# A change to a kernel

A Trainium2 kernel in raw Bass. Each change is traced through the code before it is run; then its result is given, and at the end why.

## The inputs

From the reference program:

~~~python
kernel_name = 'mk_seq_preln_d1_jaxref_r2_5c68e9'
_drawn_inputs = setup_inputs
def setup_inputs(seed: int=0):
    np.random.seed(seed)
    _w = jnp.asarray
    def _L0_attn_setup():
        import jax, jax.numpy as jnp
        import numpy as np
        import math
        B, N, E, D = (4, 4096, 512, 64)
        key = jax.random.key(seed)
        kx, kq, kk, kv, ko = jax.random.split(key, 5)
        x = jax.random.normal(kx, (B, N, E), dtype=jnp.float32)
        wq = jnp.sign(jax.random.normal(kq, (D, E), dtype=jnp.float32)) / math.sqrt(E)
        wk = jnp.sign(jax.random.normal(kk, (D, E), dtype=jnp.float32)) / math.sqrt(E)
        wv = jnp.sign(jax.random.normal(kv, (D, E), dtype=jnp.float32)) / math.sqrt(E)
        wo = jnp.sign(jax.random.normal(ko, (E, D), dtype=jnp.float32)) / math.sqrt(D)
        return {'x': x, 'wq': wq, 'wk': wk, 'wv': wv, 'wo': wo}
    _L0_attn_in = _L0_attn_setup()
    def _L0_ffn_setup():
        import jax, jax.numpy as jnp
        import numpy as np
        EPS = 1e-06
        SINKHORN_ITERS = 8
        def _sinkhorn(logits, num_iters=SINKHORN_ITERS, eps=EPS):
            t = jnp.log(jnp.clip(logits, eps, None))
            for _ in range(num_iters):
                t = t - jax.nn.logsumexp(t, axis=-2, keepdims=True)
                t = t - jax.nn.logsumexp(t, axis=-1, keepdims=True)
            return jnp.exp(t)
        key = jax.random.key(seed)
        k1, k2, k3 = jax.random.split(key, 3)
        b, n, d, e, h = (4, 2048, 512, 8, 1)
        x = jax.random.normal(k1, (b, n, d), dtype=jnp.float32)
        gate_w = jax.random.normal(k2, (h, d, e), dtype=jnp.float32) * d ** (-0.5)
        experts = jax.random.normal(k3, (e, d, d), dtype=jnp.float32) * d ** (-0.5)
        return {'x': x, 'gate_w': gate_w, 'experts': experts}
    _L0_ffn_in = _L0_ffn_setup()
    _d = {'L0_attn_x': _L0_attn_in['x'], 'L0_attn_wq': _L0_attn_in['wq'], 'L0_attn_wk': _L0_attn_in['wk'], 'L0_attn_wv': _L0_attn_in['wv'], 'L0_attn_wo': _L0_attn_in['wo'], 'L0_ffn_gate_w': _L0_ffn_in['gate_w'], 'L0_ffn_experts': _L0_ffn_in['experts']}
    _x0 = _d['L0_attn_x']
    _d['L0_attn_x'] = jax.random.normal(jax.random.fold_in(jax.random.key(seed), 1), (8, 4096, 512), dtype=_x0.dtype)
    del _x0
    return _d
def setup_inputs(seed=0):
    import zlib
    import numpy as np
    out = dict(_drawn_inputs(seed))
    spreads = {}
    factors = {'L0_ffn_gate_w': 32.529, 'L0_ffn_experts': 31.91}
    for name, (base, spread) in spreads.items():
        noise = np.random.default_rng([zlib.crc32(name.encode()), seed]).standard_normal(out[name].shape)
        drawn = base * np.exp(spread * noise) if base else spread * noise
        out[name] = jnp.asarray(drawn.astype(out[name].dtype))
    for name, factor in factors.items():
        out[name] = (out[name] * factor).astype(out[name].dtype)
    return out
~~~

## The kernel

This version passes the check below. Parts that the changes do not touch are left out, as marked.

~~~python
from contextlib import ExitStack
def linear_attention_moe_kernel(nc, x, wq, wk, wv, wo, gate_w, experts, out):
    import concourse.bass as bass
    from concourse import mybir
    F32, F16, I32 = mybir.dt.float32, mybir.dt.float16, mybir.dt.int32
    ALU, ACT, AX = mybir.AluOpType, mybir.ActivationFunctionType, mybir.AxisListType
    P = 128
    B, N, E = x.shape
    D = wq.shape[0]
    X = experts.shape[0]
    CH = E // P
    TB = N // P
    K = B * TB
    GT = 4
    GB = TB // GT
    NG = B * GB
    RING = GB + 4
    CAP = N // X
    LN_EPS, CLIP_EPS, ITERS = 1e-5, 1e-6, 8
    OUT_SCALE = (3.0 / D) ** 0.5
    SY, SW, SQ, SGATE, SLOG, SX = 64.0, 256.0, 64.0, 16.0, 1.0 / 16, 16.0
    NC = 3 * D + X
    RB = 6
    AHEAD = 8
    TILES = -(-(K + X) // (RB * AHEAD)) * RB * AHEAD
    TABLE = TILES + AHEAD
    WIN = CAP // P + 1
    WX = WIN * X
    HT = TB // 2
    ROUNDS, SB = ITERS, 4
    BITS, BB = 30, 6
    SLOPE = 4.0
    NA = HT * P // 2
    EMPTY = float(1 << 20)
    ctx = ExitStack()
    with ctx:
        def sb(name, shape, dt):
            return ctx.enter_context(nc.sbuf_tensor(name, shape, dt))
        def pb(name, shape, dt):
            return ctx.enter_context(nc.psum_tensor(name, shape, dt))
        def sem(name):
            return ctx.enter_context(nc.semaphore(name))
        big = sb("big", [P, RING * GT * E], F32)
        xr = big[:, :].rearrange("p (l t e) -> p l t e", l=RING, t=GT)
        HE = X * CH * E // 2
# ... lines 46 to 77 left out
        rstd = sb("rstd", [P, GT], F32)
        rs = sb("rs", [P, 2, GT], F32)
        nm = sb("nm", [P, GT], F32)
        nmr = sb("nmr", [P, 2, GT], F32)
        mhalf = sb("mhalf", [P, GT], F32)
        eps_s = sb("eps_s", [P, 1], F32)
        LG = max(K + TB, (2 * P + 6 * WX) * HT // (4 * X) + 1)
        lg = sb("lg", [P, LG, 2 * X], F32)
        bank = [pb(f"bank{i}", [P, 512], F32) for i in range(8)]
        p_xT, p_qkv, p_out, p_en, p_qT = bank[0:2], bank[2:4], bank[4:6], bank[6], bank[7]
        p_qT16 = p_qT[:, 0:P // 2].bitcast(F16)
        sd = big[:, 2 * GT * E:]
        wall = sd[0:D, 0:3 * E].rearrange("p (m e) -> p m e", m=3)
# ... lines 91 to 94 left out
        BX, KX = B * X, K * X
# ... lines 96 to 105 left out
        m_max = sb("m_max", [P, K], F16)
        pos_i = sb("pos_i", [P, K], I32)
        lo_i = sb("lo_i", [P, K], I32)
        hi_i = sb("hi_i", [P, K], I32)
        lo16 = sb("lo16", [P, K], F16)
        hi16 = sb("hi16", [P, K], F16)
        tok_a = sb("tok_a", [P, B], F32)
        tok_b = sb("tok_b", [P, TB], F16)
        part = sb("part", [P, BX], F32)
        inv = sb("inv", [P, BX], F32)
        pair = sb("pair", [P, P], F16)
        pair_a = sb("pair_a", [P, P], F16)
        quarter = sb("quarter", [P, 1], F16)
        cnt_a = sb("cnt_a", [P, 1], F16)
# ... lines 120 to 143 left out
        before = sb("before", [P, P], F32)
# ... lines 145 to 152 left out
        iota_t = sb("iota_t", [P, TABLE], F16)
        iota_l = squares[:, :, :].rearrange("p i e -> p (i e)")[:, 0:P * HT].rearrange("p (l t) -> p l t", l=P)
        iota_c = sb("iota_c", [P, WX, HT], F16)
        mask_a = sb("mask_a", [P, X], F32)
        mask_b = sb("mask_b", [P, X], F32)
# ... lines 158 to 160 left out
        scale_s = sb("scale_s", [P, 1], F32)
        sel = sb("sel", [P, X * B], F32)
        dest = sb("dest", [P, B], F32)
        et_f = sb("et_f", [P, 2, TABLE], F32)
        et_c = sb("et_c", [P, TABLE], F32)
        et_i = sb("et_i", [P, TABLE], I32)
        empty = sb("empty", [P, TABLE], F32)
        table = sb("table", [P, TABLE], I32)
        lg16 = lg[:, :, :].rearrange("p k j -> p (k j)").bitcast(F16)
        oh_l = lg16[:, 0:2 * P * HT].rearrange("p (h l t) -> p h l t", h=2, l=P)
        oh_w = lg16[:, 2 * P * HT:2 * P * HT + 4 * WX * HT].rearrange("p (h q c t) -> p h q c t", h=2, q=2, c=WX)
        eq_w = lg16[:, 2 * P * HT + 4 * WX * HT:2 * P * HT + 6 * WX * HT].rearrange("p (h c t) -> p h c t", h=2, c=WX)
        win_list = sb("win_list", [P, B, P], F16)
        oh_t = work_c[:, 0:B * TABLE // 2].bitcast(F16).rearrange("p (b n) -> p b n", b=B)
        idx_g = sb("idx_g", [P, AHEAD], I32)
        idx_s = sb("idx_s", [P, GT], I32)
        x_v = x.rearrange("b (p g t) e -> b g p t e", p=P, t=GT)
        o_v = out.rearrange("b (p g t) e -> b g p t e", p=P, t=GT)
        s_w = sem("weights_loaded")
        s_const = sem("constants_made")
# ... lines 181 to 211 left out
        s_ep = sem("expert_rest_products_done")
        s_eh = sem("experts_high_part_done")
        s_el = sem("experts_rest_done")
# ... lines 215 to 222 left out
        s_gc = sem("gates_copied")
        s_cnt = sem("count_parts_done")
        s_cnta = sem("sign_sums_done")
        s_cand = sem("candidates_done")
        s_tot = sem("count_done")
        s_eq = sem("window_one_hots_done")
        s_ea = sem("window_one_hots_scaled")
        s_oh = sem("one_hots_done")
        s_list = sem("one_hots_summed")
        s_wl = sem("window_list_copied")
        s_place = sem("places_done")
        s_et = sem("experts_of_tiles_chain")
        s_dest = sem("places_of_windows_done")
        s_tab = sem("table_summed")
        s_table = sem("table_done")
# ... lines 238 to 251 left out
        s_idx = sem("indices_copied")
        class Chain:
            def __init__(self, eng, sem):
                self.eng, self.sem, self.n = eng, sem, 0
            def __call__(self, ins, rounds=0):
                self.n += 1
                ins.then_inc(self.sem, 1)
                self.eng.wait_ge(self.sem, rounds + self.n)
                self.eng.nop(nofuse=True)
        def by_tile(a):
            return a.rearrange("p (b t j) -> p b t j", b=B, j=X)
        def to_tiles(a):
            return a.rearrange("p (b j) -> p b j", b=B).unsqueeze(2).to_broadcast([P, B, TB, X])
# ... lines 265 to 272 left out
            def load(L, i):
                sp.dma_start(xr[:, L % RING], x_v[L // GB, L % GB]).then_inc(s_ld[i], 16)
            def store(L, i):
                sp.wait_ge(s_x1, L * GT + GT + 2)
                sp.nop(nofuse=True)
                sp.dma_start(o_v[L // GB, L % GB], xr[:, L % RING]).then_inc(s_st[i], 16)
                sp.wait_ge(s_sq, L * GT + GT * 2)
                sp.nop(nofuse=True)
# ... lines 281 to 314 left out
        def _(pool):
            count = [0]
            def link(ins):
                count[0] += 1
                ins.then_inc(s_pool, 1)
                pool.wait_ge(s_pool, count[0])
# ... lines 321 to 326 left out
            for m, v in ((ident, 1.0), (ident16, 1.0), (nid16, -1.0 / SX)):
                pool.affine_select(out=m[:, :], in_=m[:, :], compare_op=ALU.not_equal, fill=v, base=0,
                                   pattern=[[-1, P]], channel_multiplier=1).then_inc(s_const, 1)
            def rstd_of_group(L, h, first=False):
                pool.wait_ge(s_mv, (L + 1) * GT)
# ... lines 332 to 336 left out
                nc.gpsimd.tensor_scalar(vpe[:, :], mv[:, h, :, 1], LN_EPS, SY ** -2, ALU.add, ALU.mult).then_inc(s_pool, 1)
                nc.gpsimd.tensor_scalar(nm[:, :], mv[:, h, :, 0], -1.0, None, ALU.mult).then_inc(s_pool, 1)
                pool.wait_ge(s_pool, L * 3 + (count[0] + 2))
                pool.nop(nofuse=True)
# ... lines 341 to 343 left out
                nc.gpsimd.tensor_tensor(nmr[:, h], nm[:, :], rs[:, h], ALU.mult).then_inc(s_rs, 1)
                nc.gpsimd.tensor_tensor(sd0[:, bass.ts(L, GT)], vpe[:, :], rs[:, h], ALU.mult).then_inc(s_sd, 1)
            def rstd1_of_group(M):
                pool.wait_ge(s_sq, (M + 2) * GT)
                pool.wait_ge(s_r1, M + 1)
                pool.nop(nofuse=True)
                nc.gpsimd.tensor_scalar(vpe1[:, :], ssq1[:, :], 1.0 / E, LN_EPS, ALU.mult, ALU.add).then_inc(s_pool1, 1)
                pool.wait_ge(s_pool1, M + 1)
                pool.nop(nofuse=True)
                nc.gpsimd.tensor_tensor(r1[:, bass.ts(M, GT)], vpe1[:, :], mhalf[:, :], ALU.pow).then_inc(s_r1, 1)
            nc.gpsimd.memset(one1[:, :], 1.0)
            nc.gpsimd.memset(eps_s[:, :], LN_EPS * SY ** -2)
            nc.gpsimd.memset(ones1[:, :], 1.0)
            I = dict(allow_small_or_imprecise_dtypes=True)
            nc.gpsimd.iota(win_x[:, :], [[P * WIN, X]], base=0, channel_multiplier=0, **I)
            nc.gpsimd.iota(iota_t[:, :], [[1, TABLE]], base=0, channel_multiplier=0, **I)
            nc.gpsimd.iota(iota_c[:, :, :], [[1, WX], [0, HT]], base=0, channel_multiplier=0, **I)
            nc.gpsimd.iota(tok_a[:, :], [[P, B]], base=0, channel_multiplier=1, **I)
            nc.gpsimd.iota(tok_b[:, :], [[1, TB]], base=1, channel_multiplier=0, **I)
            nc.gpsimd.iota(win_f[:, :], [[-WIN, X]], base=0, channel_multiplier=1, **I)
            for r in range(BITS):
                nc.gpsimd.memset(bits_f[:, r:r + 1], float(1 << (BITS - 1 - r)))
                nc.gpsimd.memset(bits_2f[:, r:r + 1], float((1 << (BITS - 1 - r)) | (1 << (BITS - 1 - r)) // 2))
            nc.gpsimd.memset(bits_f[:, BITS:BITS + 1], 0.0)
            nc.gpsimd.memset(mask_a[:, :], 1.0)
# ... lines 369 to 380 left out
            pool.affine_select(out=pair[:, :], in_=pair[:, :], compare_op=ALU.not_equal, fill=SLOPE, base=0,
                               pattern=[[-1, P]], channel_multiplier=1).then_inc(s_const2, 1)
            pool.wait_ge(s_const2, 2)
            for q, m in enumerate((mask_a, mask_b)):
                pool.affine_select(out=m[:, :], in_=m[:, :], compare_op=ALU.is_ge, fill=0.0, base=q * WX + WIN - 1,
                                   pattern=[[WIN, X]], channel_multiplier=-1)
            pool.affine_select(out=pair[:, :], in_=pair[:, :], compare_op=ALU.not_equal, fill=SLOPE, base=BX,
                               pattern=[[-1, P]], channel_multiplier=1).then_inc(s_const2, 1)
            pool.wait_ge(s_const2, 3)
            pool.affine_select(out=pair[:, :], in_=pair[:, :], compare_op=ALU.not_equal, fill=SLOPE, base=-BX,
                               pattern=[[-1, P]], channel_multiplier=1).then_inc(s_const2, 1)
            pool.sem_inc(s_r1, 1)
            rstd_of_group(0, 0, True)
# ... lines 394 to 402 left out
            with pool.Fori(NG - GB, NG) as M:
                rstd1_of_group(M)
            nc.gpsimd.iota(iota_l, [[1, P], [0, HT]], base=0, channel_multiplier=0, **I).then_inc(s_const2, 1)
            pool.wait_ge(s_el, X * CH)
            nc.gpsimd.memset(big[:, half:half + (AHEAD + 4) * E], 0.0).then_inc(s_zero, 1)
            nc.gpsimd.memset(idx_s[:, :], int(EMPTY)).then_inc(s_zero, 1)
            pool.wait_ge(s_zero, 2)
            pool.wait_ge(s_place, 1)
            nc.gpsimd.memset(et_f[:, 0], 0.0).then_inc(s_et, 1)
            for j in range(1, X):
                nc.gpsimd.tensor_scalar(et_c[:, :], iota_t[:, :], start[:, j:j + 1], None, ALU.is_ge).then_inc(s_et, 1)
                pool.wait_ge(s_et, 2 * j)
                nc.gpsimd.tensor_tensor(et_f[:, j % 2], et_f[:, (j + 1) % 2], et_c[:, :], ALU.add).then_inc(s_et, 1)
                pool.wait_ge(s_et, 2 * j + 1)
            nc.gpsimd.tensor_copy(et_i[:, :], et_f[:, (X - 1) % 2]).then_inc(s_table, 1)
            for b in range(B):
                ins = nc.gpsimd.tensor_scalar(oh_t[:, b], iota_t[:, :], dest[:, b:b + 1], scale_s[:, :],
                                              ALU.is_equal, ALU.mult)
            ins.then_inc(s_dest, 1)
            rows = out.rearrange("b n e -> (b n) e")
            def scatter(i):
                pool.indirect_dma_start(rows, bass.IndirectOffsetOnAxis(ap=idx_s[:, i:i + 1], axis=0), yo[:, i], None,
                                        bounds_check=B * N - 1, oob_is_err=False).then_inc(s_sc[i], 16)
            for i in range(4):
                scatter(i)
            for i in range(2):
                pool.wait_ge(s_st[i], NG // 2 * 16)
            pool.wait_ge(s_table, 3)
            nq = pool.value_load(nq_i[0:1, 0:1], min_val=1, max_val=TILES // 4)
            def gather(j):
                pool.indirect_dma_start(xg[:, j], None, rows,
                                        bass.IndirectOffsetOnAxis(ap=idx_g[:, j:j + 1], axis=0),
                                        bounds_check=B * N - 1, oob_is_err=False).then_inc(s_ga[j], 16)
            pool.wait_ge(s_idx, 1)
            for j in range(AHEAD):
                gather(j)
            with pool.Fori(0, TILES // (AHEAD * RB)) as block_of_rounds:
                with pool.If(block_of_rounds * (2 * RB) < nq):
                    with pool.Fori(0, RB) as r_in_block:
                        r = block_of_rounds * RB + r_in_block
                        for h in range(2):
                            with pool.If(r * 2 + h < nq):
                                for i in range(4):
                                    n = r * AHEAD + h * 4 + i
                                    pool.wait_ge(s_fin, n + 3)
                                    pool.nop(nofuse=True)
                                    pool.wait_ge(s_idx, n + 2)
                                    pool.nop(nofuse=True)
                                    scatter(i)
# ... lines 452 to 465 left out
        def _(act):
            for h in range(2):
# ... lines 468 to 471 left out
                ins.then_inc(s_setup_a, 1)
            nc.scalar.activation(w_hi[:, :, 3 * D:NC], gw, ACT.Copy, scale=SGATE).then_inc(s_setup_a, 1)
            act.wait_ge(s_setup_pe, 3)
            nc.scalar.activation(woT[:, 0:E], bank[2][:, :], ACT.Copy).then_inc(s_setup_a, 1)
            act.wait_ge(s_setup_pe, 5)
            nc.scalar.activation(woT[:, E:E + X], bank[4][:, 0:X], ACT.Copy).then_inc(s_setup_a, 1)
            def energy(step):
                act.wait_ge(s_g, step)
                nc.scalar.activation(g_hi[:, 0:E], p_out[0][:, :], ACT.Copy, scale=OUT_SCALE / (SQ * SQ))
                nc.scalar.activation(g_hi[:, E:E + X], p_out[1][:, 0:X], ACT.Copy,
                                     scale=OUT_SCALE * SLOG / (SQ * SQ)).then_inc(s_gh, 1)
            def y(n, L, i, h):
                if i == 0:
                    act.wait_ge(s_rs, L + 1)
                    act.nop(nofuse=True)
                nc.scalar.activation(y0[:, i], xr[:, L % RING, i], ACT.Identity, bias=nmr[:, h, i:i + 1],
                                     scale=rs[:, h, i:i + 1]).then_inc(s_y, 1)
            def high(n, i):
                act.wait_ge(s_T, n + 1)
                nc.scalar.activation(y_hi[:, i], p_xT[i % 2][:, :], ACT.Copy).then_inc(s_hi, 1)
            def body(L, h, a1, a2, first=False):
                k = L * GT
                M = L - GB
                m = M * GT
                def square(i):
                    if a2:
                        if i == 0:
                            act.wait_ge(s_r1, M + 1)
                        act.wait_ge(s_nm1, M * 2 + i // 2 + 1)
                        act.nop(nofuse=True)
                        nc.scalar.activation(squares[:, i], xr[:, M % RING, i], ACT.Square, bias=nmean1[:, i:i + 1],
                                             accum_out=ssq1[:, i:i + 1]).then_inc(s_sq, 1)
                def qkv_high(i):
                    act.wait_ge(s_qkv, k + i + 1)
                    nc.scalar.activation(qkv[:, i, :, 0, :], p_qkv[i % 2][:, 0:3 * D].rearrange("p (m d) -> p m d", m=3),
                                         ACT.Copy, scale=SQ / (SY * SW)).then_inc(s_qh, 1)
                def copy_qT(i):
                    act.wait_ge(s_qt, k + i + 1)
                    act.nop(nofuse=True)
                    nc.scalar.activation(qT[:, L % RING, i], p_qT16, ACT.Copy).then_inc(s_qc, 1)
# ... lines 512 to 544 left out
            def expert_high(j):
                act.wait_ge(s_ex[j % 4], 16 * (j // 4 + 1))
                nc.scalar.activation(e_hi[:, j], e_f[:, j % 4], ACT.Copy, scale=SX).then_inc(s_eh, 1)
            def expert_rest(j):
                for c in range(CH):
                    act.wait_ge(s_ep, j * CH + c + 1)
                    nc.scalar.activation(e_lo[:, j, c], bank[6 + c % 2][:, :], ACT.Copy, scale=SX).then_inc(s_el, 1)
            expert_high(0)
            expert_high(1)
# ... lines 554 to 563 left out
            for q in range(4):
                act.wait_ge(s_gt, q + 1)
                w = HT * P // 4
                nc.scalar.activation(gT[:, q * w:(q + 1) * w], bank[1 + q][0:2 * BX, 0:w], ACT.Copy).then_inc(s_gc, 1)
            act.wait_ge(s_gc, 4)
            junk_a = qT_w[0:2 * BX, KX:KX + NA // 2].bitcast(F16)
            with act.Fori(0, BITS // BB) as r:
                for i in range(BB):
                    act.wait_ge(s_cand, r * BB + i + 1)
                    act.nop(nofuse=True)
                    with nc.allow_low_precision(reason="a sum of at most 1024 signs is exact in float16"):
                        nc.scalar.activation(junk_a, gT[:, 0:NA], ACT.Sign, bias=cand[0:2 * BX].bitcast(F32), scale=-1.0,
                                             accum_out=cnt_a[0:2 * BX]).then_inc(s_cnta, 1)
            expert_rest(X - 1)
            with act.Fori(0, B) as b:
                for h in range(2):
                    act.wait_ge(s_eq, b * 2 + h + 1)
                    act.wait_ge(s_list, b * 2 + h + 1)
                    act.nop(nofuse=True)
                    nc.scalar.activation(oh_w[:, h, 0], eq_w[:, h], ACT.Copy, scale=tok_a[:, bass.ds(b, 1)]).then_inc(s_ea, 1)
                act.wait_ge(s_list, b * 2 + 4)
                act.nop(nofuse=True)
                nc.scalar.activation(win_list[0:2 * WX, bass.ds(b, 1)], bank[1][0:2 * WX, 0:P], ACT.Copy).then_inc(s_wl, 1)
            act.wait_ge(s_table, 3)
            nq = act.value_load(nq_i[0:1, 0:1], min_val=1, max_val=TILES // 4)
            def row_high(i, n):
                act.wait_ge(s_fT, n + 1)
                nc.scalar.activation(y_hi[:, i], p_xT[i % 2][:, :], ACT.Copy).then_inc(s_fhi, 1)
            def row_sd(i, n):
                act.wait_ge(s_fmv, n + 1)
                act.nop(nofuse=True)
                nc.scalar.activation(vpe[:, i:i + 1], mv[:, 0, i, 1:2], ACT.Sqrt, bias=eps_s[:, :],
                                     scale=SY ** -2).then_inc(s_fsd, 1)
            def row_y(i, j, n):
                act.wait_ge(s_frs, n + 1)
                act.nop(nofuse=True)
                nc.scalar.activation(y0[:, i], xg[:, j], ACT.Identity, bias=nmr[:, 0, i:i + 1],
                                     scale=rstd[:, i:i + 1]).then_inc(s_fy, 1)
            nc.scalar.activation(idx_g[:, :], table[:, 0:AHEAD], ACT.Copy).then_inc(s_idx, 1)
            row_sd(0, 0)
            row_sd(1, 1)
            row_y(0, 0, 0)
            row_sd(2, 2)
            row_y(1, 1, 1)
            row_high(0, 0)
# ... lines 609 to 611 left out
            with act.Fori(0, TILES // (AHEAD * RB)) as block_of_rounds:
                with act.If(block_of_rounds * (2 * RB) < nq):
                    with act.Fori(0, RB) as r_in_block:
                        r = block_of_rounds * RB + r_in_block
                        for h in range(2):
                            with act.If(r * 2 + h < nq):
                                for i in range(4):
# ... lines 619 to 626 left out
                                    nc.scalar.activation(idx_g[:, j:j + 1], table[:, bass.ds(n + AHEAD, 1)], ACT.Copy)
                                    nc.scalar.activation(idx_s[:, i:i + 1], table[:, bass.ds(n, 1)], ACT.Copy).then_inc(s_idx, 1)
                            with act.Else():
                                act.nop()
# ... lines 631 to 635 left out
        def _(dve):
# ... lines 637 to 649 left out
            def x_stats(L, i, h):
                nc.vector.bn_stats(stats[:, h, i], xr[:, L % RING, i]).then_inc(s_bn, 1)
            def stats_ready(L, h):
                dve.wait_ge(s_ld[h], (L // 2 + 2) * 16)
                dve.wait_ge(s_rs, L + 1)
                dve.nop(nofuse=True)
            def x_moments(L, h):
                for i in range(GT):
                    dve.wait_ge(s_bn, L * GT + i + 1)
                    dve.nop(nofuse=True)
                    nc.vector.bn_aggr(mv[:, h, i], stats[:, h, i]).then_inc(s_mv, 1)
            def rest(n, i):
                dve.wait_ge(s_hi, n + 1)
                nc.vector.tensor_tensor(y_lo[:, i], p_xT[i % 2][:, :], y_hi[:, i], ALU.subtract).then_inc(s_lo, 1)
            def energy(step):
                dve.wait_ge(s_en, step)
                nc.vector.tensor_copy(en_half[:, :], p_en[:, 0:D]).then_inc(s_half, 1)
                dve.wait_ge(s_half, step)
                nc.vector.tensor_tensor(en[:, :, :], p_en[:, D:2 * D].unsqueeze(1).to_broadcast([P, 2, D]),
                                        en_half[:, :].unsqueeze(1).to_broadcast([P, 2, D]), ALU.add).then_inc(s_ec, 1)
            def g_rest(step):
                dve.wait_ge(s_gh, step)
                nc.vector.scalar_tensor_tensor(g_lo[:, 0:E], p_out[0][:, :], OUT_SCALE / (SQ * SQ), g_hi[:, 0:E],
                                               ALU.mult, ALU.subtract)
                nc.vector.scalar_tensor_tensor(g_lo[:, E:E + X], p_out[1][:, 0:X], OUT_SCALE * SLOG / (SQ * SQ),
                                               g_hi[:, E:E + X], ALU.mult, ALU.subtract).then_inc(s_gl, 1)
            def body(L, h, a1, a2, first=False):
                k = L * GT
                M = L - GB
                m = M * GT
                def qkv_rest(i):
                    if a1:
                        dve.wait_ge(s_qh, k + i + 1)
                        nc.vector.scalar_tensor_tensor(
                            qkv[:, i, :, 1, :], p_qkv[i % 2][:, 0:3 * D].rearrange("p (m d) -> p m d", m=3),
                            SQ / (SY * SW), qkv[:, i, :, 0, :], ALU.mult, ALU.subtract)
                        w = slice(0, 2 * X if a2 else X)
                    else:
                        dve.wait_ge(s_qkv, k + i + 1)
                        dve.nop(nofuse=True)
                        w = slice(X, 2 * X)
                    nc.vector.tensor_copy(lg[:, k + i, w], p_qkv[i % 2][:, 3 * D + w.start:3 * D + w.stop]).then_inc(s_ql, 1)
                def add(i):
                    if a2:
                        dve.wait_ge(s_sq, m + i + 1)
                        dve.nop(nofuse=True)
                        dve.wait_ge(s_o, m + i + 1)
                        nc.vector.scalar_tensor_tensor(xr[:, M % RING, i], p_out[i % 2][:, :], 1.0 / SQ,
                                                       xr[:, M % RING, i], ALU.mult, ALU.add,
                                                       accum_out=sum1[:, i:i + 1]).then_inc(s_x1, 1)
                def means(i):
                    if a2:
                        dve.wait_ge(s_x1, m + i + 3)
                        nc.vector.tensor_scalar(nmean1[:, i - 1:i + 1], sum1[:, i - 1:i + 1], -1.0 / E, None,
                                                ALU.mult).then_inc(s_nm1, 1)
# ... lines 705 to 749 left out
            V = nc.vector
            A, Bw, Cw = work_a[:, :], work_b, work_c
            G = gates[:, :]
            def tiles(a):
                return a.rearrange("p (k j) -> p k j", j=X)
            def rows_(a):
                return a.unsqueeze(2).to_broadcast([P, K, X])
            def by_expert(a):
                return a.rearrange("p (b j t) -> p b j t", b=B, j=X)
            def sums(a):
                return V.tensor_reduce(part[:, :].rearrange("p (b j) -> p b j", b=B), by_expert(a), AX.X, ALU.add)
# ... lines 761 to 790 left out
            chain(V.tensor_scalar(pair_a[:, :], pair[:, :], -0.5, None, ALU.mult))
            V.tensor_copy(cand[:, :], bits_i[:, 0:1]).then_inc(s_cand, 1)
            chain(V.tensor_tensor(mask[:, :], mask_a[:, :], mask_b[:, :], ALU.add))
            chain(V.scalar_tensor_tensor(win_f[:, :], mask_b[:, :], -float(WX), win_f[:, :], ALU.mult, ALU.add))
            chain(V.tensor_tensor(win_f[:, :], win_f[:, :], mask[:, :], ALU.mult))
            chain(V.tensor_reduce(win_s[:, :], win_f[:, :], AX.X, ALU.add))
            chain(V.scalar_tensor_tensor(mask_b[:, :], mask_a[:, :], float(TB), mask_b[:, :], ALU.mult, ALU.add))
            chain(V.tensor_reduce(scale_s[:, :], mask_b[:, :], AX.X, ALU.add))
            dve.wait_ge(s_gc, 4)
            with dve.Fori(0, BITS // BB) as r:
                n0 = chain.n
                for i in range(BB):
                    dve.wait_ge(s_cand, r * BB + i + 1)
                    dve.nop(nofuse=True)
# ... lines 805 to 813 left out
                    V.tensor_scalar(c_f, total1, cand_up[0:T2].bitcast(F32), cand_down[0:T2].bitcast(F32),
                                    ALU.min, ALU.max).then_inc(s_cand, 1)
                assert chain.n - n0 == BB
            chain.n += (BITS // BB - 1) * BB
# ... lines 818 to 820 left out
            dve.wait_ge(s_tot, BITS + 1)
            V.tensor_scalar(c_f, total1, succ[0:T2], c_f, ALU.min, ALU.max).then_inc(s_cand, 1)
            dve.wait_ge(s_cand, BITS + 2)
            V.tensor_scalar(junk, gT, c_f, -CAP / 2, ALU.is_gt, ALU.add, accum_out=cnt[0:T2]).then_inc(s_cnt, 1)
            V.tensor_scalar(spread[0:BX, 0], ones1[0:BX, :], c_f[0:BX], None, ALU.mult)
            dve.wait_ge(s_tot, BITS + 2)
            chain(V.tensor_scalar(need1[0:BX], total1[0:BX], -1.0 / SLOPE, None, ALU.mult))
            V.tensor_scalar(spread[0:BX, 1], ones1[0:BX, :], need1[0:BX], None, ALU.mult).then_inc(s_cnt, 1)
            def by_row(a):
                return a.rearrange("p (b t j) -> p b j t", b=B, j=X)
            def rows3(a):
                return a.rearrange("p (b j t) -> p b j t", b=B, j=X)
            def rows2(a):
                return a.rearrange("p (r t) -> p r t", t=TB)
            def of_row(a):
                return a.unsqueeze(2).to_broadcast([P, BX, TB])
            def of_row3(a):
                return a.rearrange("p (b j) -> p b j", b=B).unsqueeze(3).to_broadcast([P, B, X, TB])
            def f16(a):
                b = a.bitcast(F16)
                return b[:, 0:KX], b[:, KX:2 * KX]
            def starts(scan):
                ends = rows2(scan)[:, :, TB - 1]
                V.tensor_copy(prev[:, 1:BX], ends[:, 0:BX - 1])
                chain(V.memset(prev[:, 0:1], 0.0))
                chain(V.tensor_tensor(part[:, :], ends, prev[:, :], ALU.subtract))
                V.engine_nop().then_inc(s_part, 1)
# ... lines 848 to 874 left out
            def xb(a):
                return a[:, :].rearrange("p (j b) -> p j b", j=X)
# ... lines 877 to 885 left out
            chain(V.tensor_scalar(nq_i[:, :], cum[:, X - 1:X], 1.0, 3.0, ALU.max, ALU.add))
            V.tensor_single_scalar(nq_i[:, :], nq_i[:, :], 2, ALU.arith_shift_right).then_inc(s_table, 1)
            chain(V.scalar_tensor_tensor(corr[:, :], start[:, :], float(P), xb(excl)[:, :, 0], ALU.mult, ALU.subtract))
            chain(V.tensor_tensor(xb(base_i), xb(excl), corr[:, :].unsqueeze(2).to_broadcast([P, X, B]), ALU.add))
# ... lines 890 to 897 left out
            chain(V.tensor_reduce(dest[:, :], sel[:, :].rearrange("p (j b) -> p b j", j=X), AX.X, ALU.add))
            V.tensor_scalar(dest[:, :], dest[:, :], win_s[:, :], None, ALU.add).then_inc(s_place, 1)
            places = A
            chain(V.tensor_tensor(rows2(places), rows2(prefix), of_row(lim[:, :]), ALU.add))
# ... lines 902 to 904 left out
            chain(V.tensor_scalar(pos_i[:, :], row[:, :], -1.0, None, ALU.add))
            V.tensor_single_scalar(lo_i[:, :], pos_i[:, :], P - 1, ALU.bitwise_and)
            chain(V.tensor_single_scalar(hi_i[:, :], pos_i[:, :], 7, ALU.arith_shift_right))
            V.tensor_copy(lo16[:, :], lo_i[:, :])
            chain(V.tensor_copy(hi16[:, :], hi_i[:, :]))
            dve.wait_ge(s_const2, 5)
            dve.sem_inc(s_list, 2)
            with dve.Fori(0, B) as b:
                for h in range(2):
                    n0 = chain.n
                    tiles_h = bass.ds((b * 2 + h) * HT, HT)
                    dve.wait_ge(s_list, b * 2 + h + 1)
                    dve.nop(nofuse=True)
                    V.tensor_tensor(eq_w[:, h], iota_c[:, :, :], hi16[:, tiles_h].unsqueeze(1).to_broadcast([P, WX, HT]),
                                    ALU.is_equal).then_inc(s_eq, 1)
                    V.tensor_tensor(oh_l[:, h], iota_l, lo16[:, tiles_h].unsqueeze(1).to_broadcast([P, P, HT]), ALU.is_equal)
                    dve.wait_ge(s_eq, b * 2 + h + 1)
                    V.tensor_tensor(oh_w[:, h, 1], eq_w[:, h], tok_b[:, h * HT:(h + 1) * HT].unsqueeze(1).to_broadcast([P, WX, HT]),
                                    ALU.mult).then_inc(s_oh, 1)
            dve.wait_ge(s_tab, 1)
            chain(V.tensor_scalar(empty[:, :], bank[2][:, 0:TABLE], 0.0, EMPTY + 1.0, ALU.is_equal, ALU.mult))
            V.scalar_tensor_tensor(table[:, :], bank[2][:, 0:TABLE], -1.0, empty[:, :], ALU.add, ALU.add).then_inc(s_table, 1)
            dve.wait_ge(s_table, 3)
            nq = dve.value_load(nq_i[0:1, 0:1], min_val=1, max_val=TILES // 4)
            def row_stats(n, j, r):
                i = j % 4
                dve.wait_ge(s_ga[j], r * 16 + 16)
                dve.nop(nofuse=True)
                V.bn_stats(stats[:, 0, i], xg[:, j]).then_inc(s_fbn, 1)
                dve.wait_ge(s_fbn, n + 1)
                dve.nop(nofuse=True)
                V.bn_aggr(mv[:, 0, i], stats[:, 0, i]).then_inc(s_fmv, 1)
            def row_rstd(n, i):
                dve.wait_ge(s_fsd, n + 1)
                V.reciprocal(rstd[:, i:i + 1], vpe[:, i:i + 1]).then_inc(s_frc, 1)
                dve.wait_ge(s_frc, n + 1)
                V.scalar_tensor_tensor(nmr[:, 0, i:i + 1], mv[:, 0, i, 0:1], -1.0, rstd[:, i:i + 1],
                                       ALU.mult, ALU.mult).then_inc(s_frs, 1)
            def row_rest(i, n):
                dve.wait_ge(s_fhi, n + 1)
                V.tensor_tensor(y_lo[:, i], p_xT[i % 2][:, :], y_hi[:, i], ALU.subtract).then_inc(s_flo, 1)
# ... lines 946 to 977 left out
        def _(pe):
# ... lines 979 to 1004 left out
            def zero_energy(start):
                return nc.tensor.matmul(p_en[:, 0:P], zero16[:, :], zero16[:, :], start=start, stop=not start)
            def g_product(step):
                pe.wait_ge(s_ec, step)
                pe.wait_ge(s_x1, (step - 1) * TB + 2)
                en_w = en[:, :, :].rearrange("p r d -> p (r d)")
                nc.tensor.matmul(p_out[0][:, :], en_w, woT[:, 0:E], start=True, stop=True)
                nc.tensor.matmul(p_out[1][:, 0:X], en_w, woT[:, E:E + X], start=True, stop=True).then_inc(s_g, 1)
            def transpose(n, i):
                pe.wait_ge(s_y, n + 1)
                for c in range(CH):
                    ins = nc.tensor.transpose(p_xT[i % 2][:, c * P:(c + 1) * P], y0[:, i, c * P:(c + 1) * P],
                                              ident[:, :])
                ins.then_inc(s_T, 1)
            def attend(M, i):
                pe.wait_ge(s_x1, M * GT + i + 1)
                pe.nop(nofuse=True)
                for g, start in ((g_hi, True), (g_lo, False)):
                    ins = nc.tensor.matmul(p_out[i % 2][:, :], qT[:, M % RING, i], g[:, 0:E], start=start, stop=not start)
                ins.then_inc(s_o, 1)
            def project(k, i):
                pe.wait_ge(s_ql, k + i + 1)
                pe.nop(nofuse=True)
                pe.wait_ge(s_lo, k + i + 3)
                for c in range(CH):
                    f = slice(c * P, (c + 1) * P)
                    nc.tensor.matmul(p_qkv[i % 2][:, 0:NC], y_hi[:, i, f], w_hi[:, c], start=c == 0, stop=False)
                    nc.tensor.matmul(p_qkv[i % 2][:, 0:NC], y_hi[:, i, f], w_lo[:, c], start=False, stop=False)
                    ins = nc.tensor.matmul(p_qkv[i % 2][:, 0:NC], y_lo[:, i, f], w_hi[:, c], start=False, stop=c == CH - 1)
                return ins
            def body(L, a1, a2, first=False, last=False):
                k = L * GT
                M = L - GB
                def energy_and_qT(i):
                    if a1:
                        pe.wait_ge(s_ql, k + i + 3)
                        pe.wait_ge(s_qc, k + i + 1)
                        nc.tensor.transpose(p_qT16, qkv[:, i, 0].rearrange("p a d -> p (a d)"), ident16[:, :])
                        nc.tensor.matmul(p_en[:, 0:P], qkv[:, i, 2].rearrange("p a d -> p (a d)"),
                                         qkv[:, i, 1].rearrange("p a d -> p (a d)"), start=False,
                                         stop=False).then_inc(s_qt, 1)
# ... lines 1046 to 1093 left out
            def expert_rest(j):
                pe.wait_ge(s_eh, j + 1)
                pe.wait_ge(s_ex[j % 4], 16 * (j // 4 + 1))
                for c in range(CH):
                    if j * CH + c >= 2:
                        pe.wait_ge(s_el, j * CH + c - 1)
                    p_ex = bank[6 + c % 2][:, :]
                    nc.tensor.matmul(p_ex, ident[:, :], e_f[:, j % 4, c], start=True, stop=False)
                    nc.tensor.matmul(p_ex, nid16[:, :], e_hi[:, j, c], start=False, stop=True).then_inc(s_ep, 1)
# ... lines 1103 to 1117 left out
            def half_above(step):
                pe.wait_ge(s_cand, step)
                pe.nop(nofuse=True)
                nc.tensor.matmul(bank[5][0:T2, 0:1], pair[0:T2, 0:T2], quarter[0:T2], start=True, stop=False)
# ... lines 1122 to 1139 left out
            expert_rest(X - 1)
            pe.wait_ge(s_part, ROUNDS + 1)
            nc.tensor.matmul(bank[0][:, 0:BX], before[:, :], part[:, :], start=True, stop=True).then_inc(s_sum, 1)
            pe.wait_ge(s_part, ROUNDS + 2)
            nc.tensor.matmul(bank[0][:, 0:BX], before[:, :], part[:, :], start=True, stop=True)
            nc.tensor.matmul(bank[0][:, BX:2 * BX], ones1[:, :], part[:, :], start=True, stop=True).then_inc(s_sum, 1)
            pe.sem_inc(s_wl, 1)
            with pe.Fori(0, B) as b:
                pe.wait_ge(s_wl, b + 1)
                for h in range(2):
                    pe.wait_ge(s_oh, b * 2 + h + 1)
                    pe.wait_ge(s_ea, b * 2 + h + 1)
                    for t in range(HT):
                        ins = nc.tensor.matmul(bank[1][0:2 * WX, 0:P], oh_w[:, h, :, :, t].rearrange("p q c -> p (q c)"),
                                               oh_l[:, h, :, t], start=h == 0 and t == 0, stop=h == 1 and t == HT - 1)
                    ins.then_inc(s_list, 1)
            pe.wait_ge(s_dest, 1)
            pe.wait_ge(s_wl, B + 1)
            for b in range(B):
                ins = nc.tensor.matmul(bank[2][:, 0:TABLE], win_list[0:2 * WX, b], oh_t[0:2 * WX, b], start=b == 0,
                                       stop=b == B - 1)
            ins.then_inc(s_tab, 1)
            pe.wait_ge(s_table, 3)
            pe.wait_ge(s_el, X * CH)
            nq = pe.value_load(nq_i[0:1, 0:1], min_val=1, max_val=TILES // 4)
            def row_transpose(i, n):
                pe.wait_ge(s_fy, n + 1)
                for c in range(CH):
                    ins = nc.tensor.transpose(p_xT[i % 2][:, c * P:(c + 1) * P], y0[:, i, c * P:(c + 1) * P], ident[:, :])
                ins.then_inc(s_fT, 1)
# ... lines 1170 to 1197 left out
_INS = ["L0_attn_x", "L0_attn_wq", "L0_attn_wk", "L0_attn_wv", "L0_attn_wo", "L0_ffn_gate_w", "L0_ffn_experts"]
def kernel(**inputs):
# ... lines 1200 to 1205 left out
    for name in _INS:
        a = _np.ascontiguousarray(inputs[name])
        arrays[f"in_{name}_dram"] = a
        args.append(nc.dram_tensor(f"in_{name}_dram", a.shape, _mybir.dt.from_np(a.dtype), kind="ExternalInput").ap())
    shape = inputs["L0_attn_x"].shape
    args.append(nc.dram_tensor("out_0_dram", shape, _mybir.dt.float32, kind="ExternalOutput").ap())
# ... lines 1212 to 1215 left out
~~~

## The check

Each version is built for the chip and then run in the instruction-level simulator with its race detector on. The run must end, and the outputs must be finite and agree with the reference within bounds. A version can fail by a data race, a semaphore race, a deadlock, NaN or inf, wrong values, a read of memory that it has not written, or a refusal by the build. The simulator fills memory that was never written with NaN and refuses most reads of bytes that still belong to an earlier tile.

## Change 1, to the kernel above

~~~diff
--- before.py
+++ after.py
@@ -81,7 +81,7 @@
         nmr = sb("nmr", [P, 2, GT], F32)
         mhalf = sb("mhalf", [P, GT], F32)
         eps_s = sb("eps_s", [P, 1], F32)
-        LG = max(K + TB, (2 * P + 6 * WX) * HT // (4 * X) + 1)
+        LG = max(K + TB, (2 * P + 4 * WX) * HT // (4 * X) + 1)
         lg = sb("lg", [P, LG, 2 * X], F32)
         bank = [pb(f"bank{i}", [P, 512], F32) for i in range(8)]
         p_xT, p_qkv, p_out, p_en, p_qT = bank[0:2], bank[2:4], bank[4:6], bank[6], bank[7]
@@ -109,8 +109,8 @@
         hi_i = sb("hi_i", [P, K], I32)
         lo16 = sb("lo16", [P, K], F16)
         hi16 = sb("hi16", [P, K], F16)
-        tok_a = sb("tok_a", [P, B], F32)
-        tok_b = sb("tok_b", [P, TB], F16)
+        tok_i = sb("tok_i", [P, TB], F16)
+        tok_v = sb("tok_v", [P, TB], F16)
         part = sb("part", [P, BX], F32)
         inv = sb("inv", [P, BX], F32)
         pair = sb("pair", [P, P], F16)
@@ -168,9 +168,10 @@
         table = sb("table", [P, TABLE], I32)
         lg16 = lg[:, :, :].rearrange("p k j -> p (k j)").bitcast(F16)
         oh_l = lg16[:, 0:2 * P * HT].rearrange("p (h l t) -> p h l t", h=2, l=P)
-        oh_w = lg16[:, 2 * P * HT:2 * P * HT + 4 * WX * HT].rearrange("p (h q c t) -> p h q c t", h=2, q=2, c=WX)
-        eq_w = lg16[:, 2 * P * HT + 4 * WX * HT:2 * P * HT + 6 * WX * HT].rearrange("p (h c t) -> p h c t", h=2, c=WX)
+        oh_w = lg16[:, 2 * P * HT:2 * P * HT + 2 * WX * HT].rearrange("p (h c t) -> p h c t", h=2, c=WX)
+        eq_w = lg16[:, 2 * P * HT + 2 * WX * HT:2 * P * HT + 4 * WX * HT].rearrange("p (h c t) -> p h c t", h=2, c=WX)
         win_list = sb("win_list", [P, B, P], F16)
+        win_b = sb("win_b", [P, B - 1, P], F16)
         oh_t = work_c[:, 0:B * TABLE // 2].bitcast(F16).rearrange("p (b n) -> p b n", b=B)
         idx_g = sb("idx_g", [P, AHEAD], I32)
         idx_s = sb("idx_s", [P, GT], I32)
@@ -226,7 +227,8 @@
         s_cand = sem("candidates_done")
         s_tot = sem("count_done")
         s_eq = sem("window_one_hots_done")
-        s_ea = sem("window_one_hots_scaled")
+        s_wb = sem("window_batches_done")
+        s_tab8 = sem("first_entries_done")
         s_oh = sem("one_hots_done")
         s_list = sem("one_hots_summed")
         s_wl = sem("window_list_copied")
@@ -358,8 +360,7 @@
             nc.gpsimd.iota(win_x[:, :], [[P * WIN, X]], base=0, channel_multiplier=0, **I)
             nc.gpsimd.iota(iota_t[:, :], [[1, TABLE]], base=0, channel_multiplier=0, **I)
             nc.gpsimd.iota(iota_c[:, :, :], [[1, WX], [0, HT]], base=0, channel_multiplier=0, **I)
-            nc.gpsimd.iota(tok_a[:, :], [[P, B]], base=0, channel_multiplier=1, **I)
-            nc.gpsimd.iota(tok_b[:, :], [[1, TB]], base=1, channel_multiplier=0, **I)
+            nc.gpsimd.iota(tok_i[:, :], [[1, TB]], base=-N // 2, channel_multiplier=TB, **I)
             nc.gpsimd.iota(win_f[:, :], [[-WIN, X]], base=0, channel_multiplier=1, **I)
             for r in range(BITS):
                 nc.gpsimd.memset(bits_f[:, r:r + 1], float(1 << (BITS - 1 - r)))
@@ -416,8 +417,7 @@
                 pool.wait_ge(s_et, 2 * j + 1)
             nc.gpsimd.tensor_copy(et_i[:, :], et_f[:, (X - 1) % 2]).then_inc(s_table, 1)
             for b in range(B):
-                ins = nc.gpsimd.tensor_scalar(oh_t[:, b], iota_t[:, :], dest[:, b:b + 1], scale_s[:, :],
-                                              ALU.is_equal, ALU.mult)
+                ins = nc.gpsimd.tensor_scalar(oh_t[:, b], iota_t[:, :], dest[:, b:b + 1], None, ALU.is_equal)
             ins.then_inc(s_dest, 1)
             rows = out.rearrange("b n e -> (b n) e")
             def scatter(i):
@@ -575,15 +575,11 @@
                         nc.scalar.activation(junk_a, gT[:, 0:NA], ACT.Sign, bias=cand[0:2 * BX].bitcast(F32), scale=-1.0,
                                              accum_out=cnt_a[0:2 * BX]).then_inc(s_cnta, 1)
             expert_rest(X - 1)
-            with act.Fori(0, B) as b:
-                for h in range(2):
-                    act.wait_ge(s_eq, b * 2 + h + 1)
-                    act.wait_ge(s_list, b * 2 + h + 1)
-                    act.nop(nofuse=True)
-                    nc.scalar.activation(oh_w[:, h, 0], eq_w[:, h], ACT.Copy, scale=tok_a[:, bass.ds(b, 1)]).then_inc(s_ea, 1)
-                act.wait_ge(s_list, b * 2 + 4)
-                act.nop(nofuse=True)
-                nc.scalar.activation(win_list[0:2 * WX, bass.ds(b, 1)], bank[1][0:2 * WX, 0:P], ACT.Copy).then_inc(s_wl, 1)
+            for b in range(B):
+                act.wait_ge(s_list, b * 2 + 2)
+                nc.scalar.activation(win_list[0:WX, b], bank[1 + 5 * (b % 2)][0:WX, 0:P], ACT.Copy).then_inc(s_wl, 1)
+            act.wait_ge(s_tab8, 1)
+            nc.scalar.activation(idx_g[:, :], table[:, 0:AHEAD], ACT.Copy).then_inc(s_idx, 1)
             act.wait_ge(s_table, 3)
             nq = act.value_load(nq_i[0:1, 0:1], min_val=1, max_val=TILES // 4)
             def row_high(i, n):
@@ -599,7 +595,6 @@
                 act.nop(nofuse=True)
                 nc.scalar.activation(y0[:, i], xg[:, j], ACT.Identity, bias=nmr[:, 0, i:i + 1],
                                      scale=rstd[:, i:i + 1]).then_inc(s_fy, 1)
-            nc.scalar.activation(idx_g[:, :], table[:, 0:AHEAD], ACT.Copy).then_inc(s_idx, 1)
             row_sd(0, 0)
             row_sd(1, 1)
             row_y(0, 0, 0)
@@ -794,8 +789,7 @@
             chain(V.scalar_tensor_tensor(win_f[:, :], mask_b[:, :], -float(WX), win_f[:, :], ALU.mult, ALU.add))
             chain(V.tensor_tensor(win_f[:, :], win_f[:, :], mask[:, :], ALU.mult))
             chain(V.tensor_reduce(win_s[:, :], win_f[:, :], AX.X, ALU.add))
-            chain(V.scalar_tensor_tensor(mask_b[:, :], mask_a[:, :], float(TB), mask_b[:, :], ALU.mult, ALU.add))
-            chain(V.tensor_reduce(scale_s[:, :], mask_b[:, :], AX.X, ALU.add))
+            chain(V.scalar_tensor_tensor(tok_v[:, :], tok_i[:, :], 0.0, tok_i[:, :], ALU.is_ge, ALU.add))
             dve.wait_ge(s_gc, 4)
             with dve.Fori(0, BITS // BB) as r:
                 n0 = chain.n
@@ -908,22 +902,32 @@
             V.tensor_copy(lo16[:, :], lo_i[:, :])
             chain(V.tensor_copy(hi16[:, :], hi_i[:, :]))
             dve.wait_ge(s_const2, 5)
-            dve.sem_inc(s_list, 2)
-            with dve.Fori(0, B) as b:
+            def batch_of_windows(b):
+                dve.wait_ge(s_wl, b + 1)
+                V.tensor_scalar(win_b[0:WX, b - 1], win_list[0:WX, b], 0.0, float(b * N), ALU.not_equal, ALU.mult).then_inc(s_wb, 1)
+            for b in range(B):
                 for h in range(2):
-                    n0 = chain.n
-                    tiles_h = bass.ds((b * 2 + h) * HT, HT)
-                    dve.wait_ge(s_list, b * 2 + h + 1)
-                    dve.nop(nofuse=True)
+                    tiles_h = slice((b * 2 + h) * HT, (b * 2 + h + 1) * HT)
+                    if b > 0:
+                        dve.wait_ge(s_list, b * 2 + h - 1)
                     V.tensor_tensor(eq_w[:, h], iota_c[:, :, :], hi16[:, tiles_h].unsqueeze(1).to_broadcast([P, WX, HT]),
                                     ALU.is_equal).then_inc(s_eq, 1)
                     V.tensor_tensor(oh_l[:, h], iota_l, lo16[:, tiles_h].unsqueeze(1).to_broadcast([P, P, HT]), ALU.is_equal)
                     dve.wait_ge(s_eq, b * 2 + h + 1)
-                    V.tensor_tensor(oh_w[:, h, 1], eq_w[:, h], tok_b[:, h * HT:(h + 1) * HT].unsqueeze(1).to_broadcast([P, WX, HT]),
+                    V.tensor_tensor(oh_w[:, h], eq_w[:, h], tok_v[:, h * HT:(h + 1) * HT].unsqueeze(1).to_broadcast([P, WX, HT]),
                                     ALU.mult).then_inc(s_oh, 1)
+                if b > 1:
+                    batch_of_windows(b - 1)
+            batch_of_windows(B - 1)
+            def entries(f):
+                v, e = bank[2][:, f], empty[:, f]
+                chain(V.tensor_scalar(e, v, 0.0, EMPTY, ALU.is_equal, ALU.mult))
+                chain(V.scalar_tensor_tensor(e, v, 0.0, e, ALU.is_lt, ALU.add))
+                chain(V.scalar_tensor_tensor(e, v, N / 2 - 1.0, e, ALU.add, ALU.add))
+                return V.tensor_tensor(table[:, f], bank[3][:, f], e, ALU.add)
             dve.wait_ge(s_tab, 1)
-            chain(V.tensor_scalar(empty[:, :], bank[2][:, 0:TABLE], 0.0, EMPTY + 1.0, ALU.is_equal, ALU.mult))
-            V.scalar_tensor_tensor(table[:, :], bank[2][:, 0:TABLE], -1.0, empty[:, :], ALU.add, ALU.add).then_inc(s_table, 1)
+            entries(slice(0, AHEAD)).then_inc(s_tab8, 1)
+            entries(slice(AHEAD, TABLE)).then_inc(s_table, 1)
             dve.wait_ge(s_table, 3)
             nq = dve.value_load(nq_i[0:1, 0:1], min_val=1, max_val=TILES // 4)
             def row_stats(n, j, r):
@@ -1143,21 +1147,28 @@
             pe.wait_ge(s_part, ROUNDS + 2)
             nc.tensor.matmul(bank[0][:, 0:BX], before[:, :], part[:, :], start=True, stop=True)
             nc.tensor.matmul(bank[0][:, BX:2 * BX], ones1[:, :], part[:, :], start=True, stop=True).then_inc(s_sum, 1)
-            pe.sem_inc(s_wl, 1)
-            with pe.Fori(0, B) as b:
+            def table_of_batch(b):
+                if b == 0:
+                    pe.wait_ge(s_dest, 1)
                 pe.wait_ge(s_wl, b + 1)
+                ins = nc.tensor.matmul(bank[2][:, 0:TABLE], win_list[0:WX, b], oh_t[0:WX, b], start=b == 0, stop=b == B - 1)
+                if b > 0:
+                    pe.wait_ge(s_wb, b)
+                    ins = nc.tensor.matmul(bank[3][:, 0:TABLE], win_b[0:WX, b - 1], oh_t[0:WX, b], start=b == 1, stop=b == B - 1)
+                return ins
+            for b in range(B):
+                if b == 1:
+                    pe.wait_ge(s_el, 4 * X)
+                if b > 1:
+                    pe.wait_ge(s_wl, b - 1)
                 for h in range(2):
                     pe.wait_ge(s_oh, b * 2 + h + 1)
-                    pe.wait_ge(s_ea, b * 2 + h + 1)
                     for t in range(HT):
-                        ins = nc.tensor.matmul(bank[1][0:2 * WX, 0:P], oh_w[:, h, :, :, t].rearrange("p q c -> p (q c)"),
-                                               oh_l[:, h, :, t], start=h == 0 and t == 0, stop=h == 1 and t == HT - 1)
+                        ins = nc.tensor.matmul(bank[1 + 5 * (b % 2)][0:WX, 0:P], oh_w[:, h, :, t], oh_l[:, h, :, t],
+                                               start=h == 0 and t == 0, stop=h == 1 and t == HT - 1)
                     ins.then_inc(s_list, 1)
-            pe.wait_ge(s_dest, 1)
-            pe.wait_ge(s_wl, B + 1)
             for b in range(B):
-                ins = nc.tensor.matmul(bank[2][:, 0:TABLE], win_list[0:2 * WX, b], oh_t[0:2 * WX, b], start=b == 0,
-                                       stop=b == B - 1)
+                ins = table_of_batch(b)
             ins.then_inc(s_tab, 1)
             pe.wait_ge(s_table, 3)
             pe.wait_ge(s_el, X * CH)
~~~

### Trace

1. The hunks in order.
 - `LG` shrinks its second term.
 - `tok_a`/`tok_b` become `tok_i`/`tok_v`, both fp16 [128, 32].
 - `oh_w` loses its q dimension, `eq_w` moves, and `win_b` [128, 7, 128] fp16 is new.
 - `s_ea` goes; `s_wb` and `s_tab8` arrive.
 - Pool makes one iota for `tok_i` and drops `scale_s` from `oh_t`.
 - ACT's window loop is unrolled, alternating banks 1 and 6; the `idx_g` copy moves up behind `s_tab8`.
 - DVE makes `tok_v`, unrolls the one-hots, adds `batch_of_windows` and decodes with `entries`.
 - PE drops `sem_inc(s_wl)`, unrolls, and adds bank 3 sums.

2. Sizes. B=8, N=4096, TB=32, K=256, X=8, WIN=5, WX=40, HT=16, CH=4. TILES is ceil(264/48)*48=288 and TABLE=296. The old `LG` is max(288, 249) and the new is max(288, 209), so it stays 288. `lg16` holds 288*16*2=9216 halves. `oh_l` takes 0..4096, `oh_w` 4096..5376, `eq_w` 5376..6656. These are disjoint and inside. SBUF grows by 1792+128-96=1824 bytes per partition. Many allocations are left out, so the total cannot be formed.

3. Is the token encoding exact? `tok_i` = -2048 + 32p + t, from -2048 to 2047, which fp16 holds exactly. `tok_v` adds 1 where it is at least 0, giving -2048..-1 and 1..2048, never zero and still exact. The old value was TB*(p+128b)+t+1, and `x_v` puts token 32p+tile at partition p, so the meaning agrees.

4. Decode in `entries`. For v=-2048: e=0, then 1, then v+2047+1=0. For v=-1: 2047. For v=1: 1+2047+0=2048. For v=2048: 4095. For v=0: 2^20+2047, above `bounds_check=B*N-1`=32767, so it is skipped as before. The last operation adds bank 3, which holds b*4096 for b=1..7 and 0 for batch 0. The largest product constant, 28672, is 7*2^12, exact in fp16. Each list place and table cell receives one nonzero term, as the old single-token sum with offset 1 also required. Values are right.

5. Operand legality. Each `entries` instruction has one PSUM input (`bank[2]` or `bank[3]`) and any other tensor input from SBUF (`empty`). The Trainium skill's PSUM page allows VectorE at most one tensor input from PSUM, so this holds. Outputs go to SBUF. Pool's `tensor_scalar` touches `iota_t`, `dest` and `oh_t`, all SBUF. The matmuls have stationary [128, 40] by moving [128, 128], then [40, 128] by [40, 296]; outputs fit a 512-column bank.

6. Who writes `tok_i` before DVE reads it? The Pool iota precedes the `pair` affine selects that increment `s_const2`. `pair_a` is computed from `pair` on DVE before `tok_v`. The exact DVE wait lies in left-out lines 761 to 790. Pool's queue is FIFO per Q7, so a later Pool instruction completing implies the iota on every core. `win_f`, whose iota comes after `tok_i`'s, is also read earlier on DVE. The later `s_const2` 5 still guards `iota_l`. `tok_v` is chained, so its readers follow its completion.

7. Semaphore `s_list`. The old bias of 2 is gone, and PE increments once per half. DVE at (b,h) waits `b * 2 + h - 1`. For b=1,h=0 that is 1, which is PE finishing (0,0); for b=3,h=1 it is 6, PE finishing (2,1); for b=7,h=1 it is 14, PE finishing (6,1). Each is the last reader of slot h in `oh_l` and `oh_w`. It also implies the earlier `oh_w` product read `eq_w`. `eq_w` is written before `dve.wait_ge(s_eq, b * 2 + h + 1)` and read after. ACT waits `b * 2 + 2`: 2, 4, ..., 16, the second half of each batch.

8. Semaphore `s_wl`. PE's own increment is removed, so ACT alone brings it to 1..8. PE at b=2 waits 1 (batch 0 copied out of bank 1), at b=3 waits 2 (batch 1 out of bank 6), at b=7 waits 6 (batch 5 out of bank 6). DVE's `batch_of_windows(b)` waits b+1, so `win_list[0:WX, b]` is complete. Its calls run 1 (at b=2) to 6 (at b=7), then 7, so `s_wb` counts in order and PE's `wait_ge(s_wb, b)` names `win_b[.., b-1]`. Each of these semaphores has a single incrementing engine.

9. Can bank 6 collide with the expert remainder? `expert_rest` uses `bank[6 + c % 2]`, written by PE and read by ACT with `s_el`. PE at b=1 waits `s_el` for 4*X=32, equal to X*CH, the whole count. So ACT has finished all such reads. DVE's earlier use through `p_en` belongs to the attention phase, long before its `s_oh` increments.

10. Bank 3. ACT copied `gT` from banks 1 to 4, ending with `s_gc` 4. DVE waits `s_gc` 4 before the counting loop, and PE waits on DVE's `s_oh` before these matmuls. Lines 1122 to 1139 are left out, and any use there is not guessed at. Bank 3 starts with `start=b == 1` and bank 2 with `start=b == 0`; these are different banks, so the zero regions do not clear each other. The `s_tab` increment sits on the last bank 3 matmul. The skill's TensorE page says matmuls complete in program order, so bank 2 is done too.

11. Does a cycle exist? DVE at b=2 waits for batch 1 to be copied only after issuing batch 2's one-hots. ACT needs `s_list` 4; PE needs `s_oh` 4 and `s_el` 32. ACT reaches its window loop after `expert_rest(X - 1)`, and PE runs its own `expert_rest(X - 1)` before its loop. At b=7 DVE's waits of 13 and 14 concern PE's batch 6, which needs `s_wl` 5. The final table sums need `s_dest`, from Pool, which waits on `s_place` and `s_el`, both already behind. No cycle.

12. The early `idx_g` copy. `entries(slice(0, AHEAD))` ends with `s_tab8`; ACT waits 1 and reads `table[:, 0:8]`. DVE's second call writes columns 8..295 of `table` and `empty`, disjoint. `s_idx` still becomes 1 there, and Pool gathers after both `s_table` 3 and `s_idx` 1. `s_table` still sums to 3: `et_i`, `nq_i` and the second `entries`. Later row work on banks waits for that 3, after DVE's reads of banks 2 and 3.

13. Removed names. `scale_s` is no longer written, and its one printed reader is gone. The change to `mask_b` that went with it came after `mask` and `win_f` had used it, so `win_s` is unchanged for rows 0..39. Only rows 0:WX of `win_list` and `win_b` are written and only those are read. The removed `nofuse` nops separated waits in register loops; the static waits still stand directly before their instructions.

14. Weighing. No fault was found. The riskiest new access is PE writing bank 6 for b=1, closed by `pe.wait_ge(s_el, 4 * X)`; next is bank 3, closed by `s_gc` through `s_oh`. What remains open is the unprinted SBUF total, with 1824 more bytes, and the left-out lines. The forecast is a pass.

Verdict before the run: it passes the check (chance of passing: 88 in 100).

### Result

The version passed the check. It also gave the right result on a Trainium2 chip.

## Why change 1 passed

A near version failed with a data race:

~~~text
PsumBankConflict: PSUM bank conflict (core 0): PE WRITE(bank6) and the earlier Activation READ(bank6) both use PSUM bank 6, partitions 0-31, and nothing orders them: the earlier instruction is Activation instruction #1389 and engine PE is only synchronized with Activation instructions through #1388.
Prior Instruction I-2039 : ACT Activation wait:S[expert_rest_products_done]>=31 out=[dt.float16@big_set+31744:[[49152, 128], [1, 512]]] in=[dt.float32@bank6_set:[[512, 128], [1, 512]], 0, 16, 0] func=ActivationFunctionType.Copy  update:S[experts_rest_done]++1
[cut]
~~~

From that version to this one:

~~~diff
--- before.py
+++ after.py
@@ -1158,4 +1158,6 @@
                 return ins
             for b in range(B):
+                if b == 1:
+                    pe.wait_ge(s_el, 4 * X)
                 if b > 1:
                     pe.wait_ge(s_wl, b - 1)
~~~

The easiest place to break was bank 6. `expert_rest` reads it on ACT through `bank[6 + c % 2]`, and the odd batches now accumulate in `bank[1 + 5 * (b % 2)]`, which is bank 6 for b=1.

PE's own loop does not cover the last two ACT reads. Before product k it waits `s_el` for k-1, so the last product, index 31, waits only for 30. The bank 6 read of j=7, c=2 (index 30) is therefore not ordered before later PE work.

The near version lacked `if b == 1: pe.wait_ge(s_el, 4 * X)`. Its message names an ACT read of bank 6 that waits `expert_rest_products_done` for at least 31, which is index 30, and says PE is synchronized only through #1388, one instruction short of #1389. With the wait at 32, equal to X*CH, every such read is complete before the b=1 matmuls.

The kernel before the change summed windows in `bank[1]` only, and its printed later wait `pe.wait_ge(s_el, X * CH)` stood before the row loop.

The deciding rule comes from the message and the PSUM skill page: two engines on the same bank and quadrant must be ordered. Whether the near version collides on a chip was not run. This version also gave the right result on a chip.

The trace in hindsight. The forecast was right. Step 9 decided it: it found the shared bank 6 and closed it with the wait for 32, which is the line the near version lacked. It did not work out that PE's own waits stop at 30, so it showed the line sufficient without showing it needed. Steps 2, 6 and 10 touched left-out lines: the SBUF total, the exact DVE wait before `tok_v`, and possible use of bank 3 in lines 1122 to 1139. The pass settles that the build found space and that the race detector saw no fault in the other two places.

To carry over. When an accumulation moves to a PSUM bank that an earlier pipelined loop used, count how far the producer's own waits reach: a loop that waits two reads behind leaves by itself the last two reads unordered, so unless something else already orders the new writer after those of its bank, it needs a wait that covers them, such as one for the full count.
